# A change to a kernel

A Trainium2 kernel in raw Bass. Each change is traced through the code before it is run; then its result is given, and at the end why.

## The inputs

From the reference program:

~~~python
kernel_name = 'mk_adaln_d2_jaxref_r8_abd6d9'
~~~

The reference program's inputs, by name, type and shape:

~~~text
L0_attn_x: float32 [1, 1024, 256]
L0_attn_Wq: float32 [2048, 256]
L0_attn_Wk: float32 [512, 256]
L0_attn_Wv: float32 [512, 256]
L0_attn_Wo: float32 [256, 2048]
L0_attn_q_scale: float32 [128]
L0_attn_k_scale: float32 [128]
L0_ffn_w_gate: float32 [256, 64]
L0_ffn_w_shared_up: float32 [256, 128]
L0_ffn_w_shared_down: float32 [64, 256]
L0_ffn_w_up: float32 [64, 256, 64]
L0_ffn_w_down: float32 [64, 32, 256]
L0_c: float32 [1, 256]
L0_wmod: float32 [256, 1536]
L1_attn_log_A_diag: float32 [128]
L1_attn_B_mat: float32 [128, 256]
L1_attn_C_mat: float32 [256, 128]
L1_attn_D_vec: float32 [256]
L1_attn_ln_w: float32 [256]
L1_attn_ln_b: float32 [256]
L1_ffn_gate_weight: float32 [8, 256]
L1_ffn_gate_up_proj: float32 [8, 1024, 256]
L1_ffn_down_proj: float32 [8, 256, 512]
L1_c: float32 [1, 256]
L1_wmod: float32 [256, 1536]
~~~

## The kernel

This version passes the check below. Parts that the changes do not touch are left out, as marked.

~~~python
import concourse.bass as bass
from concourse import mybir
from contextlib import ExitStack
F32 = mybir.dt.float32
F32R = mybir.dt.float32r
BF16 = mybir.dt.bfloat16
I32 = mybir.dt.int32
U32 = mybir.dt.uint32
ALU = mybir.AluOpType
ACT = mybir.ActivationFunctionType
AX = mybir.AxisListType
P = 128
T, D = 1024, 256
NT = T // P
KC = D // P
NG, HPG, HD = 4, 4, 128
# ... lines 17 to 22 left out
QKV = HPG * HD + 2 * HD
# ... lines 24 to 29 left out
MASKED = -1e30
EPS_Q = 1e-6
EPS_LN = 1e-5
RSQRT_SEED = float(0x5F3759DF)
NEWTON = 3
# ... lines 35 to 37 left out
PHASE = 4 * HPG
PVLAG = 6
# ... lines 40 to 42 left out
FIRST = -12
# ... lines 44 to 48 left out
SPREAD = 136
UNITS = 2 * (1 + IT0)
# ... lines 51 to 56 stand in the diff
NUNITS = 3
ROTATING = (4, 5, 7)
# ... lines 59 to 77 left out
                out.append((k, u, 4 * u, min(4, blocks(k) - 4 * u)))
    return out
# ... lines 80 to 86 stand in the diff
                out.append(("kv", 4 * half + t))
            if s == every * t + 1:
                out.append(("q", 4 * half + t))
            if s == every * t + 3:
                out.append(("qt", 4 * half + t))
        if s == (11 if every == 1 else 14):
            out.append(("kt", half))
# ... lines 94 to 100 stand in the diff
    return None
def bank_plan():
    order, at, groups, needed, first_unit, whole_head = [], {}, 0, {}, {}, {}
    for n in range(FIRST, LAST):
        row = at.setdefault(n, [])
        def take(kind, index, detail=None):
# ... lines 107 to 116 left out
        for kind, index in projection_at(n):
# ... lines 118 to 125 left out
        for half in range(2):
# ... lines 127 to 146 left out
def program(nc, x_d, w_attn_d, w_out_d, qk_scale_d, gate0_d, ffn0_d, c_d, wmod_d, const_d,
            ssm_vec_d, bmat_d, cmat_d, lnwb_d, gate1_d, gate_up_d, down1_d, out_d, wt0_d, rows1_d, pairs1_d):
    ctx = ExitStack()
    def sem(name):
        return ctx.enter_context(nc.semaphore(name))
    def keep(name, shape, dt=F32):
        return ctx.enter_context(nc.sbuf_tensor(name, shape, dt))
    with ctx:
        x = keep("x", [P, NT, D])
        ident = keep("ident", [P, P])
# ... lines 157 to 163 left out
        modc = keep("modc", [P, 2, 8])
        opc = keep("opc", [P, 2, 8])
        csb = keep("csb", [P, 4, P])
        gates = keep("gates", [P, 4, D])
        one = keep("one", [P, 1])
        ccol = keep("ccol", [P, 4])
        cth = keep("cth", [P, 4])
        csil = keep("csil", [P, 4])
        qks = keep("qks", [P, 2])
        stat = keep("stat", [P, NT, 6])
        mv = keep("mv", [P, NT, 2])
        shift = keep("shift", [P, NT])
        rs_in = keep("rs_in", [P, NT * 5])
        rs_y = keep("rs_y", [P, NT * 5])
        rs_t = keep("rs_t", [P, NT * 5])
        def stage(*specs):
            with ExitStack() as s:
                return [s.enter_context(nc.sbuf_tensor(name, shape, dt)) for name, shape, dt in specs]
        (hT_hi, hT_lo) = stage(("hT_hi", [P, KC, T], F32R), ("hT_lo", [P, KC, T], F32R))
# ... lines 183 to 187 left out
        def weights(name, shape, dt=F32):
            return first_layer.enter_context(nc.sbuf_tensor(name, shape, dt))
        wqkv_hi = weights("wqkv_hi", [P, KC, QKV], F32R)
        (wqkv_raw,) = stage(("wqkv_raw", [P, KC, QKV], F32))
        (wqkv_lo,) = stage(("wqkv_lo", [P, KC, QKV], F32R))
        weights("under_wqkv", [P, KC, QKV])
        q_f = weights("q_f", [P, 2, HPG * HD])
        k_f = weights("k_f", [P, 4, HD])
        sq = weights("sq", [P, HPG * HD])
        sqk = weights("sqk", [P, HD])
        hT_a, xn_a, wmod, const, gmag, gsgn, grow = stage(
            ("hT_a", [P, KC, T], F32), ("xn_a", [P, NT, D], F32),
            ("wmod", [P, KC, 6 * D], F32), ("const", [P, 4 * P + 1], F32),
            ("gmag", [P, 2, D], F32), ("gsgn", [P, 2, D], F32), ("grow", [P, 2, D], F32))
        qT_hi, qT_lo = [], []
        for c in range(2):
            qT_hi.append(weights(f"qT_hi{c}", [P, HPG, 512], F32R))
            qT_lo.append(weights(f"qT_lo{c}", [P, HPG, 512], F32R))
        kT_hi = weights("kT_hi", [P, 3, 512], F32R)
        kT_lo = weights("kT_lo", [P, 3, 512], F32R)
        wo_hi = weights("wo_hi", [P, HPG, D], F32R)
        (wo_raw,) = stage(("wo_raw", [P, HPG, D], F32))
        (wo_lo,) = stage(("wo_lo", [P, HPG, D], F32R))
        weights("under_wo", [P, HPG, D])
        (v_hi, v_lo, prob, pT_hi, pT_lo, oT_hi, oT_lo, r_sb, o_f, mx, negb, rsum, rinv, rqs, gabs) = stage(
            ("v_hi", [P, 16, HD], F32R), ("v_lo", [P, 16, HD], F32R),
            ("prob", [P, 3, T], F32),
            ("pT_hi", [P, NUNITS, 4, 512], F32R), ("pT_lo", [P, NUNITS, 4, 512], F32R),
            ("oT_hi", [P, HPG, 512], F32R), ("oT_lo", [P, HPG, 512], F32R),
# ... lines 217 to 223 stand in the diff
        hT_h = keep("hT_h", [P, KC, 512])
        key = keep("key", [P, HT, E0])
# ... lines 226 to 237 left out
        w_sp, wbc, _, th, fa, fb, fc, hid_hi, hid_lo = stage(
# ... lines 239 to 267 left out
        x_b = keep("x_b", [P, NT, D])
        wmod1 = [wmod1_t[:, kc, :] for kc in range(KC)]
# ... lines 270 to 272 left out
        ps = ctx.enter_context(nc.psum_tensor("ps", [P, 8, 512], F32))
# ... lines 274 to 293 left out
        w_raw_in = [sem(f"w_raw_in{b}") for b in range(NW)]
        wbc_in = [sem(f"wbc_in{b}") for b in range(NC0)]
        w_high = sem("w_high")
        xg_in = [sem(f"xg_in{b}") for b in range(NXG)]
        yo_out = [sem(f"yo_out{b}") for b in range(NYO)]
        y_in = [sem(f"y_in{b}") for b in range(4)]
        (w1_loaded, rows_stored, chosen_ready, counted1, map_ready, mapped, slots_ready, owners_ready, xg_transposed,
         xgT_ready, gate_done, value_done, tanh1_done, fa1_done, hid1_done, hid_transposed, hidT_ready, expert_done,
         y_ready, y_summed) = [sem(n) for n in (
# ... lines 303 to 305 left out
        w_scaled = sem("w_scaled")
        one_ready = sem("one_ready")
        first_mod_loaded = sem("first_mod_loaded")
        rest_mod_loaded = sem("rest_mod_loaded")
        mod1_loaded = sem("mod1_loaded")
# ... lines 311 to 316 stand in the diff
        key_copied = sem("key_copied")
        x_kept = sem("x_kept")
        gates1_ready = sem("gates1_ready")
        x_shifted = sem("x_shifted")
        x_out = sem("x_out")
        def weighted_by(k):
            return 2 + k if k < IT0 else 3 + k
        def tiles_of(h):
            return range(4 * h, 4 * h + 4)
# ... lines 326 to 336 stand in the diff
            for g in range(NG):
                if g < NG - 1:
                    sp.wait_ge(projected, g * NT + NT)
                    sp.dma_start(wqkv_raw[:], w_attn_d[g + 1]).then_inc(wqkv_raw_in, 16)
                if g > 0:
                    sp.wait_ge(wo_done, g * 4)
                    sp.dma_start(wo_raw[:], w_out_d[g]).then_inc(wo_raw_in, 16)
            def load_weights(u):
                if u >= NW:
                    sp.wait_ge(down_done, u - NW + 1)
                sp.dma_start(w_raw[:, u % NW, 1, :], ffn0_d[u % (1 + IT0)]).then_inc(w_raw_in[u % NW], 16)
# ... lines 348 to 401 left out
        def _(pool):
            nc.gpsimd.memset(one[:], 1.0).then_inc(one_ready, 1)
            pool.wait_ge(one_ready, 1)
            def split(raw, hi, lo, raw_in, value, high, high_value, ready):
# ... lines 406 to 410 left out
                nc.gpsimd.tensor_tensor(lo, raw, hi, ALU.subtract).then_inc(ready, 1)
            def outputs_low(m):
                pool.wait_ge(oT_hi_done, m + 1)
                nc.gpsimd.tensor_tensor(oT_lo[:, m % HPG, :], o_f[:], oT_hi[:, m % HPG, :],
                                        ALU.subtract).then_inc(oT_lo_done, 1)
            def normalise_keys(half):
                pool.wait_ge(keys_copied, 4 * half + 4)
                pool.wait_ge(qk_norm_step, half * NORM_STEPS + NORM_STEPS - 1)
# ... lines 419 to 424 stand in the diff
                pool.wait_ge(wo_scaled, g + 1)
                split(wo_raw[:], wo_hi[:], wo_lo[:], wo_raw_in, 16 * g + 16, wo_high, g + 1, wo_ready)
# ... lines 427 to 431 left out
            def weights_low(u):
                b = u % NW
                pool.wait_ge(w_high, u + 1)
                nc.gpsimd.tensor_tensor(w_sp[:, b, 1, :], w_raw[:, b, 1, :], w_sp[:, b, 0, :],
                                        ALU.subtract).then_inc(w_ready, 1)
            def shifted_rows(h):
                pool.wait_ge(gates1_ready, 2)
                pool.wait_ge(x_kept, 2 * h + 2)
# ... lines 440 to 447 stand in the diff
                    if m >= 0:
                        outputs_low(m)
                normalise_keys(2 * g + 1)
                outputs_low(2 * HPG * g)
# ... lines 452 to 481 left out
            for b in range(NB1 + ahead):
# ... lines 483 to 489 left out
                if b >= ahead:
                    d = b - ahead
                    pool.wait_ge(y_ready, d + 1)
                    nc.gpsimd.indirect_dma_start(
                        out=pairs1_d, out_offset=bass.IndirectOffsetOnAxis(ap=pair_i[:, d:d + 1], axis=0),
                        in_=yo[:, d % NYO, :], in_offset=None, bounds_check=TOPK1 * T - 1, oob_is_err=False
# ... lines 496 to 504 stand in the diff
            nc.scalar.activation(before_b[:], const[:, 2 * P:3 * P], ACT.Copy)
# ... lines 506 to 523 stand in the diff
                                     bias=modc[:, layer, col + kc:col + kc + 1],
                                     scale=opc[:, layer, col + 2 + kc:col + 3 + kc]).then_inc(h_full, 1)
            def input_high(h, kc):
                act.wait_ge(h_full, 4 + 2 * h + kc + 1)
                nc.scalar.activation(hT_hi[:, kc, 512 * h:512 * h + 512], hT_h[:, kc, :], ACT.Copy).then_inc(h_hi, 1)
            rows1 = rows1_d.rearrange("(t p) d -> p t d", p=P)
            def store_rows(h, act_count):
                act.wait_ge(rows_normed, act_count)
                if h == 1:
                    act.wait_ge(ln_normed, NT + 4)
                act.dma_start(rows1[:, 4 * h:4 * h + 4, :], xn_r[:, 4 * h:4 * h + 4, :]).then_inc(rows_stored, 16)
            def normalise_rows(shifts, tiles, last=False):
# ... lines 536 to 542 stand in the diff
                                     scale=-1.0).then_inc(logits_exp, 1)
            def combine_out(h, bank):
# ... lines 545 to 547 left out
                nc.scalar.activation(wT[:], ps[0:E0, bank, :], ACT.Copy).then_inc(wT_ready, 1)
                act.wait_ge(wT_ready, h + 1)
                act.dma_start(wt0_d[:, 512 * h:512 * h + 512], wT[:]).then_inc(wT_stored, 16)
            def rows_into_sums(h):
                act.wait_ge(banks_marked, h + 1)
                for r in range(2):
                    nc.scalar.activation(ps[:, SUMS[h] + r, :],
                                         x[:, 4 * h + 2 * r:4 * h + 2 * r + 2, :].rearrange("p r d -> p (r d)"),
                                         ACT.Copy).then_inc(x_in_sum, 1)
            def keep_rows(h):
                act.wait_ge(sums_read, h + 1)
                for r in range(2):
                    nc.scalar.activation(x[:, 4 * h + 2 * r:4 * h + 2 * r + 2, :].rearrange("p r d -> p (r d)"),
                                         ps[:, SUMS[h] + r, :], ACT.Copy).then_inc(x_kept, 1)
            def weights_high(u):
                b = u % NW
                act.wait_ge(w_scaled, u + 1)
# ... lines 565 to 571 stand in the diff
                unit = UNIT_BASE[m] + u
                act.wait_ge(p_transposed, index + 1)
                if unit >= NUNITS:
                    act.wait_ge(pv_done, UNIT_FREE[unit - NUNITS])
                nc.scalar.activation(pT_hi[:, unit % NUNITS, 0:nb, qi * P:(qi + 1) * P],
                                     ps[:, ROTATING[place % 3], 0:nb * P].rearrange("p (j t) -> p j t", j=nb),
                                     ACT.Copy).then_inc(pT_hi_done, 1)
            def softmax_step(n):
# ... lines 580 to 585 left out
                nc.scalar.activation(prob[:, n % 3, 0:w],
                                     ps[:, pair:pair + 2, :].rearrange("p b k -> p (b k)")[:, 0:w], ACT.Exp,
                                     bias=negb[:, n % 2:n % 2 + 1], scale=rqs[:, 4 * c + qi, h:h + 1],
                                     accum_out=rsum[:, m % 2, qi:qi + 1]).then_inc(exp_done, 1)
            def keys_values(j, bank):
                act.wait_ge(kv_projected, j + 1)
                nc.scalar.activation(sqk[:], ps[:, bank, 0:HD], ACT.Square,
                                     accum_out=rs_in[:, 16 + j % 4:17 + j % 4]).then_inc(key_sums, 1)
                nc.scalar.activation(v_hi[:, j % 16, :], ps[:, bank, HD:2 * HD], ACT.Copy).then_inc(v_split, 1)
                act.wait_ge(key_sums, j + 1)
            def queries(j, bank):
# ... lines 597 to 600 left out
                if j >= 2:
                    act.wait_ge(q_transposed, j - 1)
# ... lines 603 to 608 stand in the diff
                                     ACT.Copy, scale=qks[:, 0:1]).then_inc(qT_hi_done, 1)
            def keys_high(half, bank):
                act.wait_ge(k_transposed, half + 1)
                nc.scalar.activation(kT_hi[:, half % 3, :], ps[:, bank, :], ACT.Copy,
                                     scale=qks[:, 1:2]).then_inc(kT_hi_done, 1)
            def spread_sums(m, bank):
# ... lines 615 to 617 left out
                nc.scalar.activation(r_sb[:, m % 2, :], ps[:, bank, :], ACT.Copy).then_inc(r_copied, 1)
            for n in range(FIRST, LAST):
# ... lines 620 to 624 left out
                for kind, index, detail, place in BANK_AT[n]:
# ... lines 626 to 636 left out
                    elif kind == "rows":
                        modulate(0, 0, 4, index, bank)
                        input_high(0, index)
                    elif kind == "route":
# ... lines 641 to 646 stand in the diff
                    normalise_rows(1, (0, 1))
                if n == 126:
                    normalise_rows(1, (2, 3))
                m = head_at(n, OLAG)
                if m is not None:
                    act.wait_ge(o_normed, m + 1)
                    if m >= HPG and m % HPG == 0:
                        act.wait_ge(wo_done, 2 * (m // HPG))
                    nc.scalar.activation(oT_hi[:, m % HPG, :], o_f[:], ACT.Copy).then_inc(oT_hi_done, 1)
            def half_tanh(u):
# ... lines 657 to 659 left out
                nc.scalar.activation(th[:, u % 2, :], ps[:, UPS[u % 2], :], ACT.Tanh, scale=0.5).then_inc(tanh_done, 1)
# ... lines 661 to 717 left out
            def tokens_in(b):
# ... lines 719 to 721 left out
                for kc in range(KC):
                    nc.scalar.activation(xgT[:, b % 2, kc, :], ps[:, 0, kc * P:(kc + 1) * P], ACT.Identity,
                                         bias=modc[:, 1, 4 + kc:5 + kc],
                                         scale=opc[:, 1, 6 + kc:7 + kc]).then_inc(xgT_ready, 1)
# ... lines 726 to 732 left out
            for b in range(NB1 + 1):
                if b < NB1:
# ... lines 735 to 737 left out
                    nc.scalar.activation(th1[:, b % 2, :], ps[:, 4 + b % 2, :], ACT.Tanh,
                                         scale=0.5).then_inc(tanh1_done, 1)
# ... lines 740 to 744 left out
        def _(dve):
            steps = [0]
            def link(ins):
                steps[0] += 1
                ins.then_inc(vec_step, 1)
                dve.wait_ge(vec_step, steps[0])
            def root_seed(s, link_):
                link_(nc.vector.tensor_scalar(rs_y[:, s].bitcast(I32), rs_in[:, s].bitcast(I32), -0.5, RSQRT_SEED,
                                              ALU.mult, ALU.add))
            def root_step(s, link_):
                v, y, t = rs_in[:, s], rs_y[:, s], rs_t[:, s]
                link_(nc.vector.tensor_tensor(t, y, y, ALU.mult))
                link_(nc.vector.scalar_tensor_tensor(t, t, -0.5, v, ALU.mult, ALU.mult))
                link_(nc.vector.scalar_tensor_tensor(y, t, 1.5, y, ALU.add, ALU.mult))
            def of(tiles):
                return slice(tiles[0], tiles[-1] + 1)
            def stats(src, tiles, ready=lambda t: None):
                for t in tiles:
                    ready(t)
                    ins = nc.vector.bn_stats(stat[:, t, :], src(t))
                return ins
            def variances(tiles):
                for t in tiles:
# ... lines 768 to 785 stand in the diff
                link(nc.vector.tensor_scalar(sign, sign, -1.0, None, ALU.add))
                link(nc.vector.scalar_tensor_tensor(size, rows, -1.0, rows, ALU.mult, ALU.max))
                link(nc.vector.scalar_tensor_tensor(gates[:, 2 * layer:2 * layer + 2, :], size, 0.25, sign,
                                                    ALU.max, ALU.mult))
            def input_low(count, src, kc, s):
                dve.wait_ge(h_hi, count)
# ... lines 792 to 821 stand in the diff
                ins.then_inc(qk_norm_step, 1)
                dve.wait_ge(qk_norm_step, norm_steps[0])
            def norm_part(half, part):
                v, y, t = rs_in[:, 0:20], rs_y[:, 0:20], rs_t[:, 0:20]
                if part == 0:
                    dve.wait_ge(key_sums, 4 * half + 4)
                    dve.wait_ge(square_sums, 4 * half + 4)
# ... lines 829 to 852 left out
            def probs_low(index, detail, place):
# ... lines 854 to 857 left out
                dst = (slice(None), unit % NUNITS, slice(0, nb), slice(qi * P, (qi + 1) * P))
                nc.vector.tensor_tensor(pT_lo[dst],
                                        ps[:, ROTATING[place % 3], 0:nb * P].rearrange("p (j t) -> p j t", j=nb),
                                        pT_hi[dst], ALU.subtract).then_inc(pT_lo_done, 1)
            def keys_values(j, bank):
# ... lines 863 to 865 left out
                nc.vector.tensor_copy(k_f[:, j % 4, :], ps[:, bank, 0:HD]).then_inc(keys_copied, 1)
                nc.vector.tensor_tensor(v_lo[:, j % 16, :], ps[:, bank, HD:2 * HD], v_hi[:, j % 16, :],
                                        ALU.subtract).then_inc(kv_copied, 1)
            def query_sums(j):
                dve.wait_ge(squares, j + 1)
                nc.vector.reduce_sum(rs_in[:, HPG * (j % 4):HPG * (j % 4) + HPG],
# ... lines 872 to 877 stand in the diff
                    qks[:, 0:1], qT_hi[c][:, :, t * P:(t + 1) * P], ALU.mult, ALU.subtract).then_inc(qT_lo_done, 1)
            def keys_low(half, bank):
                dve.wait_ge(kT_hi_done, half + 1)
                nc.vector.scalar_tensor_tensor(kT_lo[:, half % 3, :], ps[:, bank, :], qks[:, 1:2],
                                               kT_hi[:, half % 3, :], ALU.mult, ALU.subtract).then_inc(kT_lo_done, 1)
            def add_output(y, bank):
                dve.wait_ge(wo_done, y + 1)
                t0 = 2 * (y % 4)
                nc.vector.tensor_tensor(x[:, t0:t0 + 2, :], x[:, t0:t0 + 2, :],
                                        ps[:, bank, :].rearrange("p (r d) -> p r d", r=2), ALU.add).then_inc(y_added, 1)
# ... lines 888 to 924 left out
            for n in range(FIRST, LAST):
# ... lines 926 to 960 left out
                        capped_weights(0, bank)
# ... lines 962 to 980 stand in the diff
                if n == 122:
                    variances(tiles_of(0))
                if n == 123:
                    root_steps(tiles_of(0), 2)
# ... lines 985 to 993 left out
            def gate(u):
                dve.wait_ge(tanh_done, u + 1)
                nc.vector.scalar_tensor_tensor(fa[:, u % 2, :], th[:, u % 2, :], 1.0, ps[:, UPS[u % 2], :],
                                               ALU.add, ALU.mult).then_inc(silu_done, 1)
# ... lines 998 to 1026 left out
            def scan(h):
                dve.wait_ge(a_step, 2)
                dve.wait_ge(u_done, h + 1)
                nc.vector.tensor_tensor_scan(hs[:, h * 512:h * 512 + 512], a_disc[:].to_broadcast([P, 512]),
                                             ps[:, SUMS[h], :], 0.0 if h == 0 else hs[:, 511:512], ALU.mult,
                                             ALU.add).then_inc(scanned, 1)
                dve.wait_ge(scanned, h + 1)
            def state_rows(h):
                for mc in range(KC):
                    dve.wait_ge(hc_done, 2 * h + mc + 1)
                    nc.vector.scalar_tensor_tensor(zT[:, mc, :], hT_h[:, mc, :], opd[:, mc:mc + 1],
                                                   ps[:, SUMS[h] + 1 - mc, :], ALU.mult, ALU.add).then_inc(z_ready, 1)
            def state_stats(h):
                link(stats(sums_of(h), tiles_of(h), lambda t: dve.wait_ge(z_transposed, 2 * h + (t % 4) // 2 + 1)))
            def state_weighted(h):
                for t in tiles_of(h):
                    ins = nc.vector.scalar_tensor_tensor(xn_h[:, t % 4, :], sums_of(h)(t), mv[:, t, 0:1], lnwb[:, 0, :],
                                                         ALU.subtract, ALU.mult)
                link(ins)
# ... lines 1046 to 1052 stand in the diff
                gate(u)
                if u == 0:
                    dve.wait_ge(y_added, 4 * NG)
                    link(stats(xt, tiles_of(1)))
                    variances(tiles_of(1))
# ... lines 1058 to 1212 left out
            for hf in range(2):
                for k in range(TOPK1):
                    dve.wait_ge(y_in[2 * hf + k], 16)
                    if k:
                        dve.wait_ge(y_summed, hf + 1)
                    for t in range(4 * hf, 4 * hf + 4):
                        ins = nc.vector.scalar_tensor_tensor(x[:, t, :], y_pair[k][:, t, :], wpair[:, k, t:t + 1],
                                                             x[:, t, :], ALU.mult, ALU.add)
                    ins.then_inc(x_out if k else y_summed, 1)
        @block.tensor
        def _(pe):
            def three(out, w_hi_, w_lo_, m_hi, m_lo, start, stop):
# ... lines 1225 to 1238 stand in the diff
                                              ident[:])
                ins.then_inc(ln_transposed, 1)
            def mod_columns(w, layer, bank, col, kinds):
                for i, kind in enumerate(kinds):
                    for mc in range(KC):
                        j = col + KC * i + mc
                        for kc in range(KC):
                            ins = nc.tensor.matmul(ps[:, bank, j:j + 1],
                                                   w[kc][:, kind * D + mc * P:kind * D + (mc + 1) * P],
                                                   csil[:, 2 * layer + kc:2 * layer + kc + 1],
                                                   start=(kc == 0), stop=(kc == KC - 1), skip_group_check=True)
                return ins
            def gate_rows(w, layer, bank):
                for i, kind in enumerate((2, 5)):
                    for kc in range(KC):
                        ins = nc.tensor.matmul(ps[:, bank, i * D:(i + 1) * D], csb[:, 2 * layer + kc, :],
                                               w[kc][:, kind * D:(kind + 1) * D],
                                               start=(kc == 0), stop=(kc == KC - 1), skip_group_check=True)
                return ins
            wmod0 = [wmod[:, kc, :] for kc in range(KC)]
            pe.wait_ge(c_ready, 1)
# ... lines 1260 to 1271 stand in the diff
                kind, index = BANK_ORDER[place - 3]
                if kind == "p":
# ... lines 1274 to 1284 left out
                elif kind == "rows":
                    pe.wait_ge(h_full, 4 + index + 1)
# ... lines 1287 to 1372 left out
            def up(u):
# ... lines 1374 to 1378 left out
                for v in range(2):
                    for kc in range(KC):
                        cols = slice((2 * kc + v) * P, (2 * kc + v + 1) * P)
# ... lines 1382 to 1384 left out
            def down(u):
# ... lines 1386 to 1389 left out
                for t in range(4):
                    tok = slice(t * P, (t + 1) * P)
                    ins = three(ps[:, SUMS[h] + t // 2, (t % 2) * D:(t % 2 + 1) * D], hid_hi[:, u % 2, tok],
                                hid_lo[:, u % 2, tok], w_sp[:, b, 0, 4 * P:], w_sp[:, b, 1, 4 * P:], False, False)
                ins.then_inc(down_done, 1)
# ... lines 1395 to 1406 stand in the diff
                    up(0)
                if 0 <= n < STEPS:
# ... lines 1409 to 1416 left out
                for kind, index, detail, place in BANK_AT[n]:
                    bank = ROTATING[place % 3]
# ... lines 1419 to 1428 stand in the diff
                        pe.wait_ge(q_copied, index + 1)
                        for h in range(HPG):
                            ins = nc.tensor.transpose(ps[:, bank, h * P:(h + 1) * P],
                                                      q_f[:, index % 2, h * HD:(h + 1) * HD], ident[:])
# ... lines 1433 to 1606 left out
def kernel(L0_attn_x, L0_attn_Wq, L0_attn_Wk, L0_attn_Wv, L0_attn_Wo, L0_attn_q_scale, L0_attn_k_scale,
# ... lines 1608 to 1618 left out
    for g in range(NG):
        rows = slice(g * HPG * HD, (g + 1) * HPG * HD)
        kv = slice(g * HD, (g + 1) * HD)
        cols = np.concatenate([a(L0_attn_Wq)[rows].T, a(L0_attn_Wk)[kv].T, a(L0_attn_Wv)[kv].T], axis=1)
# ... lines 1623 to 1638 left out
    const = np.concatenate([np.eye(P), np.where(n[None, :] > n[:, None], MASKED, 0.0), n[:, None] < n[None, :],
                            np.broadcast_to(n, (P, P)), n[:, None]], axis=1).astype(np.float32)
    ins = {
        "x": a(L0_attn_x).reshape(T, D),
        "w_attn": np.stack(w_attn), "w_out": np.stack(w_out),
        "qk_scale": np.stack([a(L0_attn_q_scale), a(L0_attn_k_scale)], axis=1),
        "gate0": k_on_partitions(a(L0_ffn_w_gate)), "ffn0": np.stack(ffn0),
        "c": np.concatenate([a(L0_c).reshape(KC, P).T, a(L1_c).reshape(KC, P).T], axis=1),
# ... lines 1647 to 1654 left out
    ins = {k: np.ascontiguousarray(v) for k, v in ins.items()}
# ... lines 1656 to 1664 left out
~~~

## The check

Each version is built for the chip and then run in the instruction-level simulator with its race detector on. The run must end, and the outputs must be finite and agree with the reference within bounds. A version can fail by a data race, a semaphore race, a deadlock, NaN or inf, wrong values, a read of memory that it has not written, or a refusal by the build. The simulator fills memory that was never written with NaN and refuses most reads of bytes that still belong to an earlier tile.

## Change 1, to the kernel above

~~~diff
--- before.py
+++ after.py
@@ -51,6 +51,9 @@
 NW = 7
 NC0 = 4
 SUMS = (0, 6)
+LNC = 20
+REST_LATE = 3
+INPUT_BANKS = ((1, 3), (3, 6))
 UPS = (2, 4)
 PIECES = [[[0], [1], [2, 3]], [[0, 1, 2, 3], [4, 5], [6, 7]]]
 NP = 3
@@ -80,7 +83,7 @@
 def projection_at(n):
     out = []
     for half in range(PHASES):
-        s = n - (FIRST if half == 0 else PHASE * (half - 1))
+        s = n - (FIRST if half == 0 else PHASE * (half - 1) + (REST_LATE if half == 1 else 0))
         every = 1 if half % 2 or half == 0 else 2
         for t in range(4):
             if s == every * t:
@@ -94,7 +97,7 @@
     return out
 def norm_part_at(n):
     for half in range(PHASES):
-        s = n - (FIRST if half == 0 else PHASE * (half - 1))
+        s = n - (FIRST if half == 0 else PHASE * (half - 1) + (REST_LATE if half == 1 else 0))
         part = s - (5 if half % 2 or half == 0 else 8)
         if 0 <= part < 5:
             return half, part
@@ -217,7 +220,7 @@
             ("r_sb", [P, 2, 512], F32), ("o_f", [P, 512], F32),
             ("mx", [P, 2], F32), ("negb", [P, 2], F32), ("rsum", [P, 2, 4], F32), ("rinv", [P, 2, 4], F32),
             ("rqs", [P, NT, HPG], F32), ("gabs", [P, 2, D], F32))
-        (_, wmod1_t) = stage(("under_wmod1", [P, 28 * 256], F32), ("wmod1_t", [P, KC, 6 * D], F32))
+        (_, wmod1_t) = stage(("under_wmod1", [P, 76 * 256], F32), ("wmod1_t", [P, KC, 6 * D], F32))
         first_layer.close()
         HT = NT // 2
         xn_h = keep("xn_h", [P, HT, D])
@@ -311,6 +314,12 @@
         mod_copied = sem("mod_copied")
         banks_marked = sem("banks_marked")
         x_in_sum = sem("x_in_sum")
+        c_loaded = sem("c_loaded")
+        scales_loaded = sem("scales_loaded")
+        x_rest_loaded = sem("x_rest_loaded")
+        gates0_ready = sem("gates0_ready")
+        cols_done = sem("cols_done")
+        cols_copied = sem("cols_copied")
         sums_read = sem("sums_read")
         shift_ready = sem("shift_ready")
         rows_normed = sem("rows_normed")
@@ -326,11 +335,11 @@
         block = ctx.enter_context(nc.Block())
         @block.sync
         def _(sp):
-            sp.dma_start(ccol[:], c_d).then_inc(setup_loaded, 16)
+            sp.dma_start(ccol[:], c_d).then_inc(c_loaded, 16)
+            sp.dma_start(wmod[:, :, 0:2 * D], wmod_d[:, 0, :, 0:2 * D]).then_inc(first_mod_loaded, 16)
             sp.dma_start(const[:], const_d).then_inc(setup_loaded, 16)
-            sp.dma_start(wmod[:, :, 0:2 * D], wmod_d[:, 0, :, 0:2 * D]).then_inc(first_mod_loaded, 16)
-            sp.dma_start(qks[:], qk_scale_d).then_inc(setup_loaded, 16)
             sp.dma_start(wqkv_raw[:], w_attn_d[0]).then_inc(wqkv_raw_in, 16)
+            sp.dma_start(qks[:], qk_scale_d).then_inc(scales_loaded, 16)
             sp.dma_start(wmod[:, :, 2 * D:], wmod_d[:, 0, :, 2 * D:]).then_inc(rest_mod_loaded, 16)
             sp.dma_start(wo_raw[:], w_out_d[0]).then_inc(wo_raw_in, 16)
             sp.dma_start(wmod1_t[:], wmod_d[:, 1, :, :]).then_inc(mod1_loaded, 16)
@@ -419,6 +428,7 @@
                 nc.gpsimd.tensor_tensor(k_f[:], k_f[:], rs_y[:, 16:20].unsqueeze(2).to_broadcast([P, 4, HD]),
                                         ALU.mult).then_inc(k_normed, 1)
             def output_weights(g):
+                pool.wait_ge(gates0_ready, 1)
                 pool.wait_ge(wo_raw_in, 16 * g + 16)
                 nc.gpsimd.tensor_tensor(wo_raw[:], wo_raw[:], gates[:, 0:1, :].to_broadcast([P, HPG, D]),
                                         ALU.mult).then_inc(wo_scaled, 1)
@@ -440,8 +450,9 @@
                 nc.gpsimd.tensor_tensor(x_b[:, 4 * h:4 * h + 4, :], x[:, 4 * h:4 * h + 4, :],
                                         lnwb[:, 1:2, :].to_broadcast([P, HT, D]), ALU.add).then_inc(x_shifted, 1)
             pool.wait_ge(wqkv_high, 1)
-            pool.wait_ge(ln_normed, NT)
-            nc.gpsimd.tensor_tensor(wqkv_lo[:], wqkv_raw[:], wqkv_hi[:], ALU.subtract).then_inc(wqkv_ready, 1)
+            for cols in (slice(HPG * HD, QKV), slice(0, HPG * HD)):
+                nc.gpsimd.tensor_tensor(wqkv_lo[:, :, cols], wqkv_raw[:, :, cols], wqkv_hi[:, :, cols],
+                                        ALU.subtract).then_inc(wqkv_ready, 1)
             normalise_keys(0)
             for g in range(NG):
                 for m in range(2 * HPG * g - 2, 2 * HPG * g):
@@ -496,9 +507,12 @@
                     ).then_inc(yo_out[d % NYO], 16)
         @block.scalar
         def _(act):
-            act.dma_start(x[:], x_d.rearrange("(t p) d -> p t d", p=P)).then_inc(x_loaded, 16)
-            act.wait_ge(setup_loaded, 48)
+            x_rows = x_d.rearrange("(t p) d -> p t d", p=P)
+            act.dma_start(x[:, 0:4, :], x_rows[:, 0:4, :]).then_inc(x_loaded, 16)
+            act.dma_start(x[:, 4:8, :], x_rows[:, 4:8, :]).then_inc(x_rest_loaded, 16)
+            act.wait_ge(c_loaded, 16)
             nc.scalar.activation(cth[:], ccol[:], ACT.Tanh, scale=0.5).then_inc(c_tanh, 1)
+            act.wait_ge(setup_loaded, 16)
             nc.scalar.activation(ident[:], const[:, 0:P], ACT.Copy)
             nc.scalar.activation(ident_b[:], const[:, 0:P], ACT.Copy)
             nc.scalar.activation(mask_b[:], const[:, P:2 * P], ACT.Copy)
@@ -506,18 +520,15 @@
             nc.scalar.activation(iota128[:], const[:, 3 * P:3 * P + NB1], ACT.Copy, scale=float(SLOTS1))
             nc.scalar.activation(row_id[:], const[:, 4 * P:4 * P + 1], ACT.Copy)
             nc.scalar.activation(iota[:], const[:, 3 * P:4 * P], ACT.Copy).then_inc(consts_ready, 1)
-            def modulate_input():
+            def modulate_input(hf, kc):
                 act.wait_ge(mod_ready, 1)
-                for hf in range(2):
-                    for kc in range(KC):
-                        b = 2 * hf + kc
-                        act.wait_ge(ln_transposed, b + 1)
-                        cols = hT_a[:, kc, hf * 512:hf * 512 + 512]
-                        nc.scalar.activation(cols, ps[:, 4 + b, :], ACT.Identity, bias=modc[:, 0, kc:kc + 1],
-                                             scale=opc[:, 0, 2 + kc:3 + kc]).then_inc(h_full, 1)
-                        act.wait_ge(h_full, b + 1)
-                        nc.scalar.activation(hT_hi[:, kc, hf * 512:hf * 512 + 512], cols,
-                                             ACT.Copy).then_inc(h_hi, 1)
+                b = 2 * hf + kc
+                act.wait_ge(ln_transposed, b + 1)
+                cols = hT_a[:, kc, hf * 512:hf * 512 + 512]
+                nc.scalar.activation(cols, ps[:, INPUT_BANKS[hf][kc], :], ACT.Identity, bias=modc[:, 0, kc:kc + 1],
+                                     scale=opc[:, 0, 2 + kc:3 + kc]).then_inc(h_full, 1)
+                act.wait_ge(h_full, b + 1)
+                nc.scalar.activation(hT_hi[:, kc, hf * 512:hf * 512 + 512], cols, ACT.Copy).then_inc(h_hi, 1)
             def modulate(k, layer, col, kc, bank):
                 act.wait_ge(ln_transposed, 4 + 2 * k + kc + 1)
                 nc.scalar.activation(hT_h[:, kc, :], ps[:, bank, :], ACT.Identity,
@@ -536,7 +547,7 @@
                 act.wait_ge(shift_ready, shifts)
                 for t in tiles:
                     nc.scalar.activation(xn_r[:, t, :] if last else xn_h[:, t % 4, :], x[:, t, :], ACT.Identity, bias=shift[:, t:t + 1],
-                                         scale=rs_y[:, t:t + 1]).then_inc(rows_normed, 1)
+                                         scale=rs_y[:, LNC + t:LNC + t + 1]).then_inc(rows_normed, 1)
             def inverse_sigmoids(h, bank):
                 act.wait_ge(logits_done, h + 1)
                 nc.scalar.activation(sig[:], ps[:, bank, 0:HT * E0].rearrange("p (t e) -> p t e", t=HT), ACT.Exp,
@@ -565,7 +576,8 @@
                 nc.scalar.activation(w_sp[:, b, 0, :], w_raw[:, b, 1, :], ACT.Copy).then_inc(w_high, 1)
             act.wait_ge(wqkv_raw_in, 16)
             nc.scalar.activation(wqkv_hi[:], wqkv_raw[:], ACT.Copy).then_inc(wqkv_high, 1)
-            modulate_input()
+            for kc in range(KC):
+                modulate_input(0, kc)
             def probs_high(index, detail, place):
                 k, u, j0, nb = detail
                 m, g, c, h, qi = step_of(k)
@@ -603,6 +615,8 @@
                 nc.scalar.activation(q_f[:, j % 2, :], ps[:, bank, :], ACT.Copy).then_inc(q_copied, 1)
             def queries_high(j, bank):
                 act.wait_ge(q_transposed, j + 1)
+                if j == 0:
+                    act.wait_ge(scales_loaded, 16)
                 c, t = divmod(j % NT, 4)
                 nc.scalar.activation(qT_hi[c][:, :, t * P:(t + 1) * P],
                                      ps[:, bank, :].rearrange("p (h t) -> p h t", h=HPG),
@@ -641,6 +655,8 @@
                         inverse_sigmoids(0, bank)
                     elif kind == "spread":
                         combine_out(0, bank)
+                if n in (1, 2):
+                    modulate_input(1, n - 1)
                 if 121 <= n < 124:
                     weights_high(n - 121)
                 if n == 125:
@@ -768,18 +784,20 @@
                     ins = nc.vector.bn_aggr(mv[:, t, :], stat[:, t, :])
                 link(ins)
                 s = of(tiles)
-                link(nc.vector.tensor_scalar(rs_in[:, s], mv[:, s, 1], EPS_LN, None, ALU.add))
-                root_seed(s, link)
+                link(nc.vector.tensor_scalar(rs_in[:, roots_of(tiles)], mv[:, s, 1], EPS_LN, None, ALU.add))
+                root_seed(roots_of(tiles), link)
+            def roots_of(tiles):
+                return slice(LNC + tiles[0], LNC + tiles[-1] + 1)
             def root_steps(tiles, k):
                 for _ in range(k):
-                    root_step(of(tiles), link)
+                    root_step(roots_of(tiles), link)
             def shifts(tiles):
                 s = of(tiles)
-                nc.vector.scalar_tensor_tensor(shift[:, s], mv[:, s, 0], -1.0, rs_y[:, s], ALU.mult,
+                nc.vector.scalar_tensor_tensor(shift[:, s], mv[:, s, 0], -1.0, rs_y[:, roots_of(tiles)], ALU.mult,
                                                ALU.mult).then_inc(shift_ready, 1)
             def normalise(src, dst, tiles):
                 for t in tiles:
-                    nc.vector.tensor_scalar(dst[:, t % dst.shape[1], :], src(t), mv[:, t, 0:1], rs_y[:, t:t + 1],
+                    nc.vector.tensor_scalar(dst[:, t % dst.shape[1], :], src(t), mv[:, t, 0:1], rs_y[:, LNC + t:LNC + t + 1],
                                             ALU.subtract, ALU.mult).then_inc(ln_normed, 1)
             def signed_gates(rows, sign, size, layer):
                 link(nc.vector.tensor_scalar(sign, rows, 0.0, 2.0, ALU.is_ge, ALU.mult))
@@ -792,30 +810,25 @@
                 nc.vector.tensor_tensor(hT_lo[:, kc, s], src, hT_hi[:, kc, s], ALU.subtract).then_inc(h_lo, 1)
             def prelude_low(h, kc):
                 input_low(4 + 2 * h + kc + 1, hT_h[:, kc, :], kc, slice(512 * h, 512 * h + 512))
-            dve.wait_ge(setup_loaded, 48)
             nc.vector.memset(ones_b[:], 1.0)
+            dve.wait_ge(c_loaded, 16)
             dve.wait_ge(c_tanh, 1)
             link(nc.vector.scalar_tensor_tensor(csil[:], cth[:], 1.0, ccol[:], ALU.add, ALU.mult))
             link(nc.vector.tensor_scalar(csil[:], csil[:], 0.5, None, ALU.mult))
             nc.vector.tensor_copy(csb[:], csil[:].unsqueeze(2).to_broadcast([P, 4, P])).then_inc(c_ready, 1)
+            def input_lows(hf):
+                for kc in range(KC):
+                    s = slice(hf * 512, hf * 512 + 512)
+                    input_low(2 * hf + kc + 1, hT_a[:, kc, s], kc, s)
             dve.wait_ge(x_loaded, 16)
-            link(stats(lambda t: x[:, t, :], range(NT)))
-            variances(range(NT))
-            root_steps(range(NT), NEWTON)
-            normalise(lambda t: x[:, t, :], xn_a, range(NT))
+            link(stats(lambda t: x[:, t, :], tiles_of(0)))
+            variances(tiles_of(0))
+            root_steps(tiles_of(0), NEWTON)
+            normalise(lambda t: x[:, t, :], xn_a, tiles_of(0))
             dve.wait_ge(mod_done, 1)
             nc.vector.tensor_copy(modc[:, 0, 0:4], ps[:, 0, 0:4])
             nc.vector.tensor_scalar(opc[:, 0, 0:4], ps[:, 0, 0:4], 1.0, None, ALU.add).then_inc(mod_ready, 1)
-            for hf in range(2):
-                for kc in range(KC):
-                    s = slice(hf * 512, hf * 512 + 512)
-                    input_low(2 * hf + kc + 1, hT_a[:, kc, s], kc, s)
-            dve.wait_ge(mod_done, 2)
-            nc.vector.tensor_copy(modc[:, 0, 4:8], ps[:, 2, 0:4])
-            nc.vector.tensor_scalar(opc[:, 0, 4:8], ps[:, 2, 0:4], 1.0, None, ALU.add)
-            nc.vector.tensor_copy(grow[:], ps[:, 1, :].rearrange("p (r d) -> p r d", r=2)).then_inc(mod_copied, 1)
-            dve.wait_ge(mod_copied, 1)
-            signed_gates(grow[:], gsgn[:], gmag[:], 0)
+            input_lows(0)
             norm_steps = [0]
             def norm_link(ins):
                 norm_steps[0] += 1
@@ -872,6 +885,8 @@
                                      sq[:].rearrange("p (h d) -> p h d", d=HD), AX.X).then_inc(square_sums, 1)
             def queries_low(j, bank):
                 dve.wait_ge(qT_hi_done, j + 1)
+                if j == 0:
+                    dve.wait_ge(scales_loaded, 16)
                 c, t = divmod(j % NT, 4)
                 nc.vector.scalar_tensor_tensor(
                     qT_lo[c][:, :, t * P:(t + 1) * P], ps[:, bank, :].rearrange("p (h t) -> p h t", h=HPG),
@@ -962,19 +977,36 @@
                 chain = norm_part_at(n)
                 if chain is not None:
                     norm_part(*chain)
+                if n == -2:
+                    dve.wait_ge(x_rest_loaded, 16)
+                    link(stats(lambda t: x[:, t, :], tiles_of(1)))
+                    variances(tiles_of(1))
+                if n == -1:
+                    root_steps(tiles_of(1), NEWTON)
+                    normalise(lambda t: x[:, t, :], xn_a, tiles_of(1))
+                if n == 0:
+                    dve.wait_ge(cols_done, 1)
+                    nc.vector.tensor_copy(modc[:, 0, 4:8], ps[:, 2, 0:4])
+                    nc.vector.tensor_scalar(opc[:, 0, 4:8], ps[:, 2, 0:4], 1.0, None, ALU.add).then_inc(cols_copied, 1)
+                if n == 2:
+                    input_lows(1)
                 rows = ps[:, 1, :].rearrange("p (r d) -> p r d", r=2)
-                if n == 1:
-                    dve.wait_ge(mod_done, 3)
+                for i in range(2):
+                    g = gates[:, 2 * i:2 * i + 2, :]
+                    first = (4, 10)[i]
+                    if n == first:
+                        dve.wait_ge(mod_done, 2 + i)
+                        link(nc.vector.tensor_scalar(g, rows, 0.0, 2.0, ALU.is_ge, ALU.mult))
+                    if n == first + 1:
+                        link(nc.vector.tensor_scalar(g, g, -1.0, None, ALU.add))
+                        link(nc.vector.tensor_tensor(gabs[:], rows, g, ALU.mult))
+                    if n == first + 2:
+                        nc.vector.scalar_tensor_tensor(g, gabs[:], 0.25, g, ALU.max,
+                                                       ALU.mult).then_inc((gates0_ready, gates1_ready)[i], 1)
+                if n == 9:
+                    dve.wait_ge(cols_done, 2)
                     nc.vector.tensor_copy(modc[:, 1, :], ps[:, 3, 0:8])
-                    nc.vector.tensor_scalar(opc[:, 1, :], ps[:, 3, 0:8], 1.0, None, ALU.add)
-                    link(nc.vector.tensor_scalar(gates[:, 2:4, :], rows, 0.0, 2.0, ALU.is_ge, ALU.mult))
-                if n == 3:
-                    link(nc.vector.tensor_scalar(gates[:, 2:4, :], gates[:, 2:4, :], -1.0, None, ALU.add))
-                    nc.vector.tensor_tensor(gabs[:], rows, gates[:, 2:4, :], ALU.mult).then_inc(mod_copied, 1)
-                if n == 5:
-                    dve.wait_ge(mod_copied, 2)
-                    nc.vector.scalar_tensor_tensor(gates[:, 2:4, :], gabs[:], 0.25, gates[:, 2:4, :], ALU.max,
-                                                   ALU.mult).then_inc(gates1_ready, 1)
+                    nc.vector.tensor_scalar(opc[:, 1, :], ps[:, 3, 0:8], 1.0, None, ALU.add).then_inc(cols_copied, 1)
                 if n == 121:
                     dve.wait_ge(y_added, 4 * NG - 2)
                     link(stats(lambda t: x[:, t, :], tiles_of(0)))
@@ -1046,7 +1078,7 @@
             def state_added(h):
                 dve.wait_ge(x_shifted, h + 1)
                 for t in tiles_of(h):
-                    ins = nc.vector.scalar_tensor_tensor(x[:, t, :], xn_h[:, t % 4, :], rs_y[:, t:t + 1], x_b[:, t, :],
+                    ins = nc.vector.scalar_tensor_tensor(x[:, t, :], xn_h[:, t % 4, :], rs_y[:, LNC + t:LNC + t + 1], x_b[:, t, :],
                                                          ALU.mult, ALU.add)
                 link(ins)
             for u in range(UNITS):
@@ -1225,14 +1257,13 @@
                 nc.tensor.matmul(out, w_hi_, m_hi, start=start, stop=False, skip_group_check=True)
                 nc.tensor.matmul(out, w_hi_, m_lo, start=False, stop=False, skip_group_check=True)
                 return nc.tensor.matmul(out, w_lo_, m_hi, start=False, stop=stop, skip_group_check=True)
-            def transpose_input():
-                for hf in range(2):
-                    pe.wait_ge(ln_normed, 4 * hf + 4)
-                    for kc in range(KC):
-                        for t in range(4):
-                            ins = nc.tensor.transpose(ps[:, 4 + 2 * hf + kc, t * P:(t + 1) * P],
-                                                      xn_a[:, 4 * hf + t, kc * P:(kc + 1) * P], ident[:])
-                        ins.then_inc(ln_transposed, 1)
+            def transpose_input(hf):
+                pe.wait_ge(ln_normed, 4 * hf + 4)
+                for kc in range(KC):
+                    for t in range(4):
+                        ins = nc.tensor.transpose(ps[:, INPUT_BANKS[hf][kc], t * P:(t + 1) * P],
+                                                  xn_a[:, 4 * hf + t, kc * P:(kc + 1) * P], ident[:])
+                    ins.then_inc(ln_transposed, 1)
             def transpose_rows(rows, t0, kc, bank):
                 for t in range(HT):
                     ins = nc.tensor.transpose(ps[:, bank, t * P:(t + 1) * P], rows[:, t0 + t, kc * P:(kc + 1) * P],
@@ -1260,12 +1291,8 @@
             pe.wait_ge(first_mod_loaded, 16)
             mod_columns(wmod0, 0, 0, 0, (0, 1)).then_inc(mod_done, 1)
             pe.wait_ge(consts_ready, 1)
-            transpose_input()
-            pe.wait_ge(rest_mod_loaded, 16)
-            mod_columns(wmod0, 0, 2, 0, (3, 4))
-            gate_rows(wmod0, 0, 1).then_inc(mod_done, 1)
-            pe.wait_ge(h_lo, 4)
-            pe.wait_ge(mod_copied, 1)
+            transpose_input(0)
+            pe.wait_ge(h_lo, 2)
             def bank_free(place):
                 if place < 3:
                     return
@@ -1395,12 +1422,23 @@
             pe.wait_ge(wqkv_ready, 1)
             for n in range(FIRST, LAST):
                 if n == -1:
+                    pe.wait_ge(rest_mod_loaded, 16)
+                    mod_columns(wmod0, 0, 2, 0, (3, 4)).then_inc(cols_done, 1)
+                    gate_rows(wmod0, 0, 1).then_inc(mod_done, 1)
+                if n == 1:
+                    transpose_input(1)
+                    pe.wait_ge(cols_copied, 1)
+                if n == PVLAG:
+                    pe.wait_ge(h_full, 4)
+                if n == 8:
                     pe.wait_ge(mod1_loaded, 16)
+                    pe.wait_ge(gates0_ready, 1)
                     mod_columns(wmod1, 1, 3, 0, (0, 1))
-                    mod_columns(wmod1, 1, 3, 4, (3, 4))
+                    mod_columns(wmod1, 1, 3, 4, (3, 4)).then_inc(cols_done, 1)
                     gate_rows(wmod1, 1, 1).then_inc(mod_done, 1)
                 if n == PHASE:
-                    pe.wait_ge(mod_copied, 2)
+                    pe.wait_ge(gates1_ready, 1)
+                    pe.wait_ge(cols_copied, 2)
                 if n == FIRST_UP:
                     pe.wait_ge(h_lo, 6)
                     pe.wait_ge(exp_done, STEPS)
@@ -1419,10 +1457,14 @@
                     if kind == "kv":
                         bank_free(place)
                         if index % NT == 0:
-                            pe.wait_ge(wqkv_ready, index // NT + 1)
+                            pe.wait_ge(wqkv_ready, index // NT + (2 if index else 1))
+                        if index == 4:
+                            pe.wait_ge(h_lo, 4)
                         project(ps[:, bank, 0:2 * HD], index % NT, slice(HPG * HD, QKV)).then_inc(kv_projected, 1)
                     elif kind == "q":
                         bank_free(place)
+                        if index == 0:
+                            pe.wait_ge(wqkv_ready, 2)
                         project(ps[:, bank, :], index % NT, slice(0, HPG * HD)).then_inc(projected, 1)
                     elif kind == "qt":
                         bank_free(place)
~~~

### Trace

1. The diff in order.
- Constants: `LNC = 20`, `REST_LATE = 3`, `INPUT_BANKS = ((1, 3), (3, 6))`.
- `projection_at` / `norm_part_at`: half 1 starts at n = 3 instead of 0.
- `under_wmod1` grows from 28*256 to 76*256 floats, moving `wmod1_t`.
- New semaphores: `c_loaded`, `scales_loaded`, `x_rest_loaded`, `gates0_ready`, `cols_done`, `cols_copied`.
- SP: `ccol` and `qks` get their own semaphores; loads are reordered.
- Pool: `output_weights` waits `gates0_ready`; `wqkv_lo` is made in two column pieces, and `wait_ge(ln_normed, NT)` goes.
- ACT: x loads in two halves; `modulate_input(hf, kc)`, with hf 1 at n = 1, 2, using banks 3 and 6.
- DVE: LN roots move to columns 20..27 of `rs_in/rs_y/rs_t`; tiles 4..7 are normalised at n = -2, -1; `input_lows(1)` at n = 2; gates at n = 4..6 and 10..12; columns at n = 0 and 9.
- PE: `transpose_input(1)` at n = 1; modulation matmuls at n = -1 and n = 8; new waits at 1, 6, 8, 16; `wqkv_ready` counts change.

2. Root columns. `rs_in` is `[P, NT * 5]`, 40 columns. The norm chain uses `0:20` and LN uses 20..27. The late LN of tiles 4..7 therefore leaves the key and query sums alone. Closed by `roots_of`.

3. Wqkv counts. Group 0 increments `wqkv_ready` twice and later groups once through `split`. Group 1 is complete at 3, and `index // NT + 2` gives 3 for index 8. Index 0 needs only the k/v columns, count 1, and its q waits for 2. The hi copy is finished by `wqkv_high`, so the in-place subtraction is ordered behind it. Closed.

4. PSUM banks. `modulate_input(0, ·)` reads banks 1 and 3. PE waits `h_lo` 2, which follows `h_hi` and `h_full`, before it goes on to gate rows in bank 1 (n = -1) and transposes in bank 3 (n = 1). Bank 6 is released by `wait_ge(h_full, 4)` at n = 6. Bank 3 at n = 8 lies behind the same wait. Bank 1 at n = 8 lies behind `gates0_ready`, and bank 2 from n = 1 behind `cols_copied`. The bank choice of the scores is left out; nothing printed contradicts this.

5. Can the new waits form a cycle? DVE n = -1 gives `ln_normed` 8, PE n = 1 transposes, ACT n = 1, 2 give `h_hi` 3 and 4, DVE n = 2 gives `h_lo` 4, and PE needs that for kv index 4 at n = 3. PE's `cols_copied` 1 comes from DVE n = 0, whose `cols_done` comes from PE n = -1. PE n = 8 needs DVE n = 6; PE n = 16 needs DVE n = 12 and 9. No loop appears in the printed lines. Pool's place for `output_weights(0)` is left out.

6. `wmod1_t` placement. `stage` opens and closes its tensors, so successive stages share a base. In the attention stage `v_hi` and `v_lo` take 8 KiB each, `prob` 12 (28 so far), `pT_hi` 24, `pT_lo` 24 (76), `oT_hi` 8, `oT_lo` 8. The constant 76*256 floats is 76 KiB, so the 12 KiB `wmod1_t` covers `oT_hi` and half of `oT_lo`. PE reads it at the head of n = 8. `oT_hi` is first written after head 0's PV, whose last piece stands at n = 6 + 2 = 8, behind that read in PE's order. The Trainium skill's TensorE page says matmuls complete in program order, so that read is over. The stage already reached 92 KiB with `oT_lo`, beyond 88. Closed.

7. The same arithmetic has to be done for the buffers whose lifetime was extended: `hT_a`, `xn_a`, `wmod`. Their stage opens right after `sqk` and closes at once; the next persistent tensors are `qT_hi0`, `qT_lo0`, `qT_hi1`, `qT_lo1`, 8 KiB each, then `kT_hi`. From the common base:
- `hT_a` [KC, T]: 0..8 KiB, over `qT_hi0`.
- `xn_a` [NT, D]: 8..16 KiB, over `qT_lo0`.
- `wmod` [KC, 6D]: 16..28 KiB, over `qT_hi1` and half of `qT_lo1`.
Does the late `wmod` read at n = -1 survive? `qT_hi1` and `qT_lo1` get their first columns from qt of half 1, at n = 3 + 3 = 6. PE has finished reading by then. Closed.

8. Do `hT_a` and `xn_a` survive, and does `qT_*0` survive them? For half 0, s = n + 12, `every` = 1, qt at s = t + 3, so n = -9, -8, -7, -6. There ACT runs `queries_high(j)` for j = 0..3 with c = 0 and writes `qT_hi[0][:, :, t*P:(t+1)*P]`; DVE writes `qT_lo[0]`. By the end of n = -6 all four heads of both 8 KiB tensors hold query data, head h at bytes 2h..2h+2 KiB.

9. Next, DVE at n = -1 runs `normalise(lambda t: x[:, t, :], xn_a, tiles_of(1))`. Tile t takes 1 KiB, so tiles 4..7 are bytes 4..8 KiB of `xn_a`: `qT_lo0` heads 2 and 3. ACT at n = 1 writes `hT_a[:, 0, 512:1024]`, bytes 2..4 KiB, which is `qT_hi0` head 1. At n = 2 it writes `hT_a[:, 1, 512:1024]`, bytes 6..8 KiB, head 3.

10. Are those query bytes still needed? PHASE = 4*HPG = 16 steps serve one c, four query tiles per head. Score steps 4..7 take head 1, 8..11 head 2 and 12..15 head 3 of c = 0. `step_of` is left out, but the `4 * c + qi` and `h` indexing of `rqs` and `oT_hi[:, m % HPG]` agree with it. The next writes to `qT_*[0]` are for half 2, j = 8 onward, a later phase. So head 1 and head 3 read modulated input as their high part, and heads 2 and 3 read normalised rows as their low part.

11. Did the kernel before the change have this conflict? There PE waited `h_lo` 4 before any projection, so every use of `hT_a` and `xn_a` preceded the first qT write. The new gate, `pe.wait_ge(h_lo, 2)`, covers only half 0.

12. Would it show as a race first? The overwrites are ordered: DVE finishes `queries_low(3)`, then gives `ln_normed` 8, PE transposes, ACT waits `ln_transposed`. PE's wait `h_lo` 4 for kv index 4 at n = 3 comes before the step 4 scores. At steps 0..3 PE reads head 0, bytes 0..2 KiB, which the late `hT_a` writes do not touch. So no unordered pair is found. The bytes are written and finite, so no NaN; softmax stays finite because its maximum comes from the same scores.

13. Weighing. The overwrite happens on every schedule: c = 0 queries of three of group 0's four heads are damaged for tokens 0..511, and the attention result changes by far more than rounding. A complaint about stale ownership is less likely, since these are plain tensors deliberately overlaid by address. The forecast is a run that ends with finite but wrong outputs.

Verdict before the run: it gives wrong values (chance of passing: 7 in 100).

### Result

The version read memory that it had not written, or went out of bounds.

~~~text
RuntimeError: Attempt to read data for sbuf tensor qT_hi0 (id: 52) accessed memory that's potentially conflicting with
  - hT_a (line 184, 
~~~

## Trying a fix

Steps 8 to 10 found this. The message, cut after "line 184", names `qT_hi0` (id 52) as the tensor read and `hT_a`, created at `stage`'s return line, as the conflicting one. Late rows need space unused by c = 0 queries.

~~~diff
--- before.py
+++ after.py
@@ -199,5 +199,6 @@
         sq = weights("sq", [P, HPG * HD])
         sqk = weights("sqk", [P, HD])
-        hT_a, xn_a, wmod, const, gmag, gsgn, grow = stage(
+        _, hT_a, xn_a, wmod, const, gmag, gsgn, grow = stage(
+            ("under_inputs", [P, 16 * 256], F32),
             ("hT_a", [P, KC, T], F32), ("xn_a", [P, NT, D], F32),
             ("wmod", [P, KC, 6 * D], F32), ("const", [P, 4 * P + 1], F32),
~~~

A 16 KiB pad puts `hT_a` and `xn_a` over `qT_hi1` and `qT_lo1`, first written at n = 6, behind `h_lo` 4. `wmod` then covers `kT_hi` and `kT_lo`; PE reads it at the head of n = -1, likely before that step's key transpose, which `keys_high` awaits. `const` falls on `wo_hi`, written after `gates0_ready`. The stage ends near 52 KiB, below the attention stage's end. Left-out uses of the moved root columns or of the banks could still fail. Chance of passing: 77 in 100.

The patched version passed the check.

The run confirms the placement in the simulator; the patched version was not run on a chip. The patch cures the fault: late rows no longer land on filled query tensors. It adds no wait and gives up no part of the change. Two points about the new placement rested on left-out lines: PE's reads of `wmod` before the key transpose, and the writing of `wo_hi` inside `split`. The run met no refusal there. The printed lines show no other place to mend.

## Why change 1 failed

The deciding rule is the check's own: most reads of bytes that still belong to another tensor are refused, whatever semaphores order the accesses.

In the kernel before the change, `pe.wait_ge(h_lo, 4)` preceded every projection, so both halves of `hT_a` and `xn_a` were used up before any query was stored over them.

A chip would be harmed too: by the code, scores would multiply modulated input as queries (not run).

The trace in hindsight. Steps 7 to 11 reach the cause; the byte counts hold on recount. Step 13 went wrong: "A complaint about stale ownership is less likely, since these are plain tensors deliberately overlaid by address." It assumed that address overlays escape the ownership test. The stated check makes no such exception: the simulator "refuses most reads of bytes that still belong to an earlier tile". The ownership test allows overlaying while each reader finds bytes last written under its own name. The last writer in step 9 and the later read in step 10 together give the refusal before any output is compared. Step 12 tested for a race and NaN only, and should have applied this test there.

The second overlap in step 9, `xn_a` tiles 4 to 7 over heads 2 and 3 of `qT_lo0`, is real by the same arithmetic. The patched version does not have it, since the same pad moved `xn_a` as well.

To carry over. When a change delays a write to a buffer overlaid by address, list by byte range which other tensor has been filled there meanwhile. If the overwritten bytes are then read under that tensor's name before they are written under it again, forecast for most reads the ownership refusal before wrong values, even where semaphores order every access.
